# A change to a kernel

A Trainium2 kernel in Tile. Each change is traced through the code before it is run; then its result is given, and at the end why.

## The inputs

From the reference program:

~~~python
kernel_name = 'mk_conv_attn_hybrid_d4_conv_nchw256_a631f3'
~~~

The reference program's inputs, by name, type and shape:

~~~text
x: float32 [2, 256, 32, 32]
L0_conv_Wq: float32 [256, 256]
L0_conv_bq: float32 [256]
L0_conv_Wk: float32 [256, 256]
L0_conv_bk: float32 [256]
L0_conv_Wv: float32 [256, 256]
L0_conv_bv: float32 [256]
L0_conv_Wo: float32 [256, 256]
L0_conv_bo: float32 [256]
L1_conv_gn_w: float32 [256]
L1_conv_gn_b: float32 [256]
L1_conv_w_in: float32 [1536, 256]
L1_conv_w_out: float32 [256, 512]
L1_conv_b_out: float32 [256]
L2_attn_w_qkv: float32 [768, 256]
L2_attn_b_qkv: float32 [768]
L2_attn_rel_pos: float32 [8, 127]
L2_attn_w_out: float32 [256, 256]
L2_attn_b_out: float32 [256]
L2_ffn_Wr: float32 [256, 8]
L2_ffn_br: float32 [8]
L2_ffn_ln_g: float32 [8, 256]
L2_ffn_ln_b: float32 [8, 256]
L2_ffn_W1: float32 [8, 256, 1024]
L2_ffn_b1: float32 [8, 1024]
L2_ffn_W2: float32 [8, 1024, 256]
L2_ffn_b2: float32 [8, 256]
L3_attn_Wt: float32 [256, 32]
L3_attn_Wx: float32 [256, 32]
L3_attn_bh: float32 [32]
L3_attn_Wa: float32 [32, 1]
L3_attn_ba: float32 [1]
L3_ffn_gate_w: float32 [256, 8]
L3_ffn_gate_b: float32 [8]
L3_ffn_W1: float32 [8, 256, 512]
L3_ffn_b1: float32 [8, 512]
L3_ffn_W2: float32 [8, 512, 256]
L3_ffn_b2: float32 [8, 256]
~~~

## The kernel

This version passes the check below. Parts that the changes do not touch are left out, as marked.

~~~python
from contextlib import ExitStack
import numpy as np
import concourse.bacc as bacc
import concourse.bass as bass
import concourse.tile as tile
from concourse import mybir
from concourse._compat import with_exitstack
from concourse.ap import dram_disjoint_views
from concourse.bass_utils import run_bass_kernel_spmd
from concourse.masks import make_identity
F32 = mybir.dt.float32
BF16 = mybir.dt.bfloat16
# ... lines 13 to 17 left out
PSUM = bass.MemoryType.PSUM
P = 128
B, C, N = 2, 256, 1024
T = B * N
NT = T // P
CC = C // P
CH = 512
NCH = T // CH
CHUNKS = NCH * (2 + 4)
WIN = 64
SHIFT = WIN // 2
E = 8
# ... lines 30 to 35 left out
def drain(steps):
    while True:
# ... lines 38 to 41 left out
class Steps:
    def __init__(self, steps):
        self.steps, self.done, self.value = steps, False, None
    def step(self):
        try:
            next(self.steps)
        except StopIteration as end:
            if not self.done:
                self.done, self.value = True, end.value
    def drain(self):
        while not self.done:
# ... lines 53 to 55 left out
class Stack:
    GUARDED = True
    def __init__(self, ctx, tc, ins, out):
        self.tc, self.nc, self.ins, self.out = tc, tc.nc, ins, out
        nc = self.nc
        self.const = ctx.enter_context(tc.tile_pool(name="const", bufs=1))
        self.small = ctx.enter_context(tc.tile_pool(name="small", bufs=4))
        self.ident = self.const.tile([P, P], F32, name="ident")
        make_identity(nc, self.ident)
# ... lines 65 to 82 left out
    def rsqrt(self, var, eps):
        nc = self.nc
        n = var.shape[1]
        every = self.small.tile([P, 4, n], F32, name="rs", tag=f"rs{n}")
# ... lines 87 to 96 left out
    def token_stats(self, mv, src):
        st = self.small.tile([P, 6], F32, name="ln_st")
        self.nc.vector.bn_stats(st, src)
        self.nc.vector.bn_aggr(mv, st)
    def normalise(self, dst, src, mv, eps, scalar=False):
        rs = self.rsqrt(mv[:, :, 1], eps)
        if scalar:
            shift = self.small.tile([P, src.shape[1]], F32, name="nm_shift")
            self.nc.vector.scalar_tensor_tensor(shift, mv[:, :, 0], -1.0, rs, ALU.mult, ALU.mult)
            for i in range(src.shape[1]):
                self.nc.scalar.activation(
                    dst[:, i, :], src[:, i, :], AF.Identity, bias=shift[:, i : i + 1], scale=rs[:, i : i + 1]
                )
            return rs
        for i in range(src.shape[1]):
            self.nc.vector.tensor_scalar(
                dst[:, i, :], src[:, i, :], mv[:, i, 0:1], rs[:, i : i + 1], ALU.subtract, ALU.mult
            )
        return rs
    def norm_again(self, u, var, rs, eps):
# ... lines 117 to 119 left out
        nc.vector.tensor_tensor(again, rs, rs, ALU.mult)
        nc.vector.tensor_tensor(again, again, var, ALU.mult)
        scale = self.rsqrt(again, eps)
        for i in range(n):
            nc.scalar.activation(u[:, i, :], u[:, i, :], AF.Copy, scale=scale[:, i : i + 1])
    def to_channels(self, dst, src, bank):
        nc = self.nc
        for c in range(CC):
            ps = bank(c)
            for k in range(4):
                nc.tensor.transpose(ps[:, k * P : (k + 1) * P], src[:, k, c * P : (c + 1) * P], self.ident)
            if c % 2:
                nc.scalar.copy(dst[:, c, :], ps)
            else:
                nc.vector.tensor_copy(dst[:, c, :], ps)
    def attention(self, chunks, pools):
        nc = self.nc
        p_t, p_o, p_r, sb = pools
        steps = [(c, j) for c in chunks for j in range(c["n"])]
# ... lines 139 to 141 left out
        def score(n):
# ... lines 143 to 145 left out
            for half in range(2):
                part = slice(64 * half, 64 * half + 64)
                nc.tensor.matmul(ps[part, 0, :], lhsT=ka[:, part], rhs=q[0:64, :], start=True, stop=True)
                nc.tensor.matmul(ps[part, 1, :], lhsT=kb[:, part], rhs=q[64:128, :], start=True, stop=True)
# ... lines 150 to 160 left out
        def accumulate(n):
# ... lines 162 to 165 left out
            for r, v in enumerate(c["v"](j)):
                for half in range(2):
                    part = slice(64 * half, 64 * half + 64)
                    nc.tensor.matmul(
                        c["po"][64 * r : 64 * r + 64, half, :], lhsT=v[part, :], rhs=e[part, r, :],
                        start=(j == 0), stop=(j == c["n"] - 1),
                    )
            if j == c["n"] - 1:
                o = sb.tile([P, 2, CH], F32, name="o", bufs=2)
                nc.scalar.copy(o[:, 0, :], c["po"][:, 0, :])
                nc.vector.tensor_copy(o[:, 1, :], c["po"][:, 1, :])
                c["po"] = o
        def divide(c):
# ... lines 179 to 186 left out
            nc.scalar.activation(total, ps, AF.Copy, accum_out=self.added[:, number : number + 1])
# ... lines 188 to 190 left out
            to = c["o"]()
            for half in (slice(0, CH // 2), slice(CH // 2, CH)):
                nc.vector.reciprocal(den[:, half], total[:, half])
                nc.vector.tensor_tensor(to[:, half], o[:, 0, half], den[:, half], ALU.mult)
            nc.gpsimd.tensor_tensor(inverses, inverses, den, ALU.add)
        todo = {}
        later = lambda at, *fs: todo.setdefault(at, []).extend(fs)
        at = 0
        for i, c in enumerate(chunks):
            c["at"] = at
            at += c["n"]
            c["number"] = i
            later(at + 2, lambda c=c: divide(c))
            later(at + c.get("lag", 4), c["finish"])
            for k, extras in c.get("extras", {}).items():
                later(c["at"] + k, *extras)
            if i + 1 < len(chunks):
# ... lines 208 to 214 stand in the diff
                scored += 1
# ... lines 216 to 222 stand in the diff
        sb = ctx.enter_context(self.tc.tile_pool(name="att_sb", bufs=2, side="right"))
        return pool("p_t", 2), pool("p_o", 1), pool("p_r", 2), sb
    def verdict(self):
        nc = self.nc
        tl = lambda name, shape: self.small.tile(shape, F32, name=f"vd_{name}")
        n = self.extremes.shape[1]
        with self.tc.tile_pool(name="vd_ps", bufs=1, space=PSUM) as psum:
            ps = psum.tile([1, n, P], F32, name="ps_vd")
            for r in range(n):
                nc.tensor.transpose(ps[:, r, :], self.extremes[:, r : r + 1], self.ident)
            most = tl("most", [1, n])
            nc.vector.tensor_reduce(most, ps, AX.X, ALU.max)
        ok = tl("ok", [1, n + 1])
        for r, limit in enumerate((2.0**60, 2.0**40, 2.0**40, -(2.0**-60), 20.0)):
# ... lines 237 to 249 left out
    def front(self, xT, weights, tokens, done):
        tc, nc = self.tc, self.nc
        HID = 512
        PAIRS = 4
        with ExitStack() as ctx:
            first = ExitStack()
            pool = lambda on, name, **kw: on.enter_context(tc.tile_pool(name=name, **{"bufs": 1, **kw}))
# ... lines 257 to 260 left out
            w_in, w_out, gn_w, gn_b, b_out = weights()
            wo, bo = self.load(w, "wo", "(c p) o -> p c o", p=P), self.load(w, "bo")
            self.image(xT, 1)
# ... lines 264 to 266 left out
            with ExitStack() as start:
                self.project0(
                    pool(start, "l0_xn"), pool(start, "l0_ps", bufs=4, space=PSUM), xT,
# ... lines 270 to 274 left out
            def output0(t):
                for o in range(CC):
# ... lines 277 to 282 left out
                    x = xT[:, o, t * CH : (t + 1) * CH]
                    nc.vector.scalar_tensor_tensor(x, ps, bo[:, o : o + 1], x, ALU.add, ALU.add)
            def chunk0(t, o):
                def finish():
                    if o == CC - 1:
                        output0(t)
                    if (t, o) == (NCH - 1, CC - 1):
                        first.close()
                        tokens()
                        pools1.append(pool(ctx, "l1_late", side="right"))
                cols = slice(t * CH, (t + 1) * CH)
                return {
                    "prepare": lambda: None,
                    "n": 4 * NT,
                    "q": lambda: q0[:, o, cols],
# ... lines 298 to 301 left out
                    "o": lambda: q0[:, o, cols],
# ... lines 303 to 306 left out
            pools1 = [pool(ctx, "l1_early", side="right")]
            two = pool(ctx, "l1_two", bufs=2, side="right")
            whole = w1.tile([P, P], F32, name="whole")
            nc.gpsimd.memset(whole, 1.0 / C)
            xn, v, oT, q, k = {}, {}, {}, {}, {}
            def norm(b):
                mean, rs = self.group_norm(
                    w1, p_r, xT, b, lambda ps, rows: [
                        nc.tensor.matmul(
                            ps[:, o : o + 1], lhsT=whole, rhs=rows[:, c : c + 1],
                            start=(c == 0), stop=(c == CC - 1),
                        )
                        for o in range(CC) for c in range(CC)
                    ]
                )
                xn[b] = pools1[0].tile([P, CC, N], F32, name="xn")
                for c in range(CC):
                    nc.vector.tensor_scalar(
                        xn[b][:, c, :], xT[:, c, b * N : (b + 1) * N],
                        mean[:, c : c + 1], rs[:, c : c + 1], ALU.subtract, ALU.mult,
                    )
                    nc.vector.tensor_scalar(
                        xn[b][:, c, :], xn[b][:, c, :], gn_w[:, c : c + 1], gn_b[:, c : c + 1],
                        ALU.mult, ALU.add,
                    )
                v[b] = pools1[b].tile([P, N // P, HID], F32, name="v")
            def values(b, i):
                ps = bank()
                for c in range(CC):
                    nc.tensor.matmul(
                        ps, lhsT=xn[b][:, c, i * P : (i + 1) * P], rhs=w_in[:, c, 2 * HID :],
# ... lines 338 to 375 stand in the diff
                    return oT[b][:, pair, cols]
                cols = slice(t * CH, (t + 1) * CH)
# ... lines 378 to 384 stand in the diff
                    "v": lambda j: [v[b][:, j, (2 * pair + r) * 64 : (2 * pair + r + 1) * 64] for r in range(2)],
                    "o": goes_to,
# ... lines 387 to 396 stand in the diff
                        if step < c["n"]:
                            c.setdefault("extras", {}).setdefault(step, []).append(f)
                            break
                        step -= c["n"]
            self.attention(chunks, pools)
    def project0(self, pool, psum, xT, weights, to):
        nc = self.nc
        wq, wk, wv, bq, bk, bv = weights
        q, k, v = to
        group = pool.tile([P, P // 8, 8], F32, name="group")
        nc.gpsimd.memset(group, 1.0 / 8.0)
# ... lines 408 to 413 left out
            fill=0.0, base=7, channel_multiplier=-1,
        )
        group = group.rearrange("p a b -> p (a b)")
        xn = pool.tile([P, CC, T], F32, name="xn")
        def project(weight, o, t):
            ps = psum.tile([P, CH], F32, name="ps_qk", tag="ps_row")
            for c in range(CC):
                nc.tensor.matmul(
                    ps, lhsT=weight[:, c, o * P : (o + 1) * P], rhs=xn[:, c, t * CH : (t + 1) * CH],
                    start=(c == 0), stop=(c == CC - 1),
                )
# ... lines 425 to 432 stand in the diff
                )
                for at in range(b * N, (b + 1) * N, CH):
                    for c in range(CC):
                        nc.vector.tensor_scalar(
                            xn[:, c, at : at + CH], xT[:, c, at : at + CH],
                            mean[:, c : c + 1], rs[:, c : c + 1], ALU.subtract, ALU.mult,
                        )
            for o in range(CC):
                ps = project(wk, o, t)
                for r in range(2):
                    mine, other = (slice(64 * a, 64 * a + 64) for a in (r, 1 - r))
                    to = k[mine, 2 * o + r, cols]
                    if r:
                        nc.scalar.activation(to, ps[mine], AF.Identity, bias=bk[mine, o : o + 1])
                    else:
                        nc.vector.tensor_scalar(to, ps[mine], bk[mine, o : o + 1], None, ALU.add)
                    nc.sync.dma_start(out=k[other, 2 * o + r, cols], in_=to)
            for o in range(CC):
                nc.vector.tensor_scalar(q[:, o, cols], project(wq, o, t), bq[:, o : o + 1], 0.125, ALU.add, ALU.mult)
            for i in range(t * CH // P, (t + 1) * CH // P):
                ps = psum.tile([P, C], F32, name="ps_v", tag="ps_row")
                for c in range(CC):
                    nc.tensor.matmul(
                        ps, lhsT=xn[:, c, i * P : (i + 1) * P], rhs=wv[:, c, :],
# ... lines 457 to 462 left out
    def group_norm(self, pool, psum, xT, b, average):
        nc = self.nc
        st = pool.tile([P, CC, 2, 6], F32, name="gn_st")
        mv = pool.tile([P, CC, 2], F32, name="gn_mv")
        for c in range(CC):
            for k in range(2):
                at = b * N + k * CH
                nc.vector.bn_stats(st[:, c, k, :], xT[:, c, at : at + CH])
            nc.vector.bn_aggr(mv[:, c, :], st[:, c])
        mean, var = self.pool_stats(pool, psum, mv, average)
        return mean, self.rsqrt(var, 1e-5)
    def pool_stats(self, pool, psum, mv, average):
        nc = self.nc
        n = mv.shape[1]
        out = []
        d = pool.tile([P, n], F32, name="gs_d")
        for step in range(2):
            ps = psum.tile([P, n], F32, name="ps_gs", tag="ps_row")
            average(ps, mv[:, :, 0] if step == 0 else d)
            got = pool.tile([P, n], F32, name=f"gs_{step}")
            nc.vector.tensor_copy(got, ps)
            out.append(got)
            if step == 0:
                nc.vector.tensor_tensor(d, mv[:, :, 0], got, ALU.subtract)
                nc.vector.tensor_tensor(d, d, d, ALU.mult)
                nc.vector.tensor_tensor(d, d, mv[:, :, 1], ALU.add)
# ... lines 489 to 495 left out
    def window_attention(self, t, u, uT, weights, amid):
# ... lines 497 to 499 left out
        with ExitStack() as ctx:
            w = ctx.enter_context(tc.tile_pool(name="wa_w", bufs=1))
            sb = ctx.enter_context(tc.tile_pool(name="wa_sb", bufs=2))
            psum = lambda name, bufs: ctx.enter_context(tc.tile_pool(name=name, bufs=bufs, space=PSUM))
            p_mm, p_s, p_av = psum("wa_mm", 2), psum("wa_s", 1), psum("wa_av", 1)
            w_qkv, w_out, b_qk, b_v, b_out = weights
            ps = p_mm.tile([P, C], F32, name="ps_mm")
            for c in range(CC):
                nc.tensor.matmul(
                    ps, lhsT=b_v[:, c : c + 1].to_broadcast([P, P]), rhs=w_out[:, c, :],
                    start=(c == 0), stop=(c == CC - 1),
                )
            nc.vector.tensor_tensor(b_out, b_out, ps, ALU.add)
            for i in range(NT):
                nc.gpsimd.tensor_tensor(t[:, i, :], t[:, i, :], b_out, ALU.add)
# ... lines 515 to 533 left out
            def project(g, part):
                to, first, name = ((q, 0, "qh"), (k, CC, "kh"))[part]
                to[g] = sb.tile([P, CC, CH], F32, name=name)
                for o in range(CC):
                    ps = p_mm.tile([P, CH], F32, name="ps_mm")
                    at = (first + o) * P
                    for c in range(CC):
                        nc.tensor.matmul(
                            ps, lhsT=w_qkv[:, c, at : at + P], rhs=uT[:, c, g * CH : (g + 1) * CH],
                            start=(c == 0), stop=(c == CC - 1),
                        )
                    bias_of = b_qk[:, first + o : first + o + 1]
                    nc.scalar.activation(to[g][:, o, :], ps, AF.Identity, bias=bias_of)
            def value(g):
                for i in range(4 * g, 4 * g + 4):
                    v[i] = sb.tile([P, C], F32, name="va", bufs=9)
                    ps = p_mm.tile([P, C], F32, name="ps_mm")
                    for c in range(CC):
                        nc.tensor.matmul(
                            ps, lhsT=uT[:, c, i * P : (i + 1) * P], rhs=w_qkv[:, c, 2 * C :],
                            start=(c == 0), stop=(c == CC - 1),
                        )
                    nc.scalar.copy(v[i], ps)
            def scores(g):
                s = p_s.tile([P, Q, 4, CC, WIN], F32, name="ps_s")
                for n in range(4):
                    for o in range(CC):
                        for r in range(2):
                            cols = slice(n * P + WIN * r, n * P + WIN * (r + 1))
                            for a in range(Q):
                                rows = slice(D * a, D * (a + 1))
                                nc.tensor.matmul(
                                    s[WIN * r : WIN * (r + 1), a, n, o, :], lhsT=k[g][rows, o, cols],
                                    rhs=q[g][rows, o, cols], start=True, stop=True,
                                )
                for n in range(4):
# ... lines 570 to 572 left out
                    nc.scalar.activation(e[i], s[:, :, n], AF.Exp, scale=float(D) ** -0.5)
                    nc.gpsimd.tensor_tensor(e[i], e[i], of, ALU.mult)
            spare = []
            def free(k=0):
                if not spare:
                    s = p_s.tile([P, Q, 4, CC, WIN], F32, name="ps_s")
                    spare.extend(s[:, a].rearrange("p n o q -> p (n o q)") for a in range(Q))
                spare.append(spare.pop(0))
                return spare[-1]
            outs = {}
            def values(i):
                to = av[:, :, i % 2]
                l, va = e.pop(i), v.pop(i)
                for a in range(Q):
                    for r in range(2):
                        rows = slice(WIN * r, WIN * (r + 1))
                        nc.tensor.matmul(
                            to[D * a : D * (a + 1), r, 1, :], lhsT=self.ones[rows, 0:D],
                            rhs=l[rows, a], start=True, stop=True,
                        )
                for o in range(CC):
                    for a in range(Q):
                        h = o * Q + a
                        for r in range(2):
                            rows = slice(WIN * r, WIN * (r + 1))
                            nc.tensor.matmul(
                                to[D * a : D * (a + 1), r, 0, WIN * o : WIN * (o + 1)],
# ... lines 600 to 603 left out
                nc.vector.reciprocal(rec, turn(to[:, :, 1, :]))
                outs[i] = sb.tile([P, CC, 2, WIN], F32, name="oT")
                nc.vector.tensor_tensor(outs[i], turn(to[:, :, 0, :]), rec, ALU.mult)
            def output(i):
                oT = outs.pop(i)
                ps = p_mm.tile([P, C], F32, name="ps_mm")
                for c in range(CC):
                    nc.tensor.matmul(
                        ps, lhsT=oT[:, c].rearrange("p r q -> p (r q)"), rhs=w_out[:, c, :],
# ... lines 613 to 615 left out
            stages = (lambda g: project(g, 0), lambda g: project(g, 1), scores, value)
            for stage in stages:
                stage(0)
            for i in range(NT):
                values(i)
                if i // 4 + 1 < NCH:
# ... lines 622 to 641 left out
    def tables(self):
# ... lines 643 to 645 left out
        tmp = ctx.enter_context(self.tc.tile_pool(name="dp_tmp", bufs=1))
# ... lines 647 to 657 left out
        self.spare = tl("spare", [P, BOTH])
# ... lines 659 to 661 left out
        before = tmp.tile([P, P], F32, name="dp_before")
# ... lines 663 to 666 left out
        self.before = tl("before_bf", [P, P], BF16)
        nc.vector.tensor_copy(self.before, before)
        W = N // P * E
# ... lines 670 to 673 left out
        same = tmp.tile([W, W + E], F32, name="dp_same")
        nc.vector.tensor_scalar(same, low, 0.0, None, ALU.is_equal)
        later = tmp.tile([W, W + E], F32, name="dp_later")
# ... lines 677 to 702 left out
        ps = bank(1)[:, 0 : 4 * 32 * J].rearrange("p (k j) -> p k j", k=4)
# ... lines 704 to 741 left out
    def dispatch(self, pool, keep, bank, hots, before=None):
# ... lines 743 to 745 left out
        W = NT * E
# ... lines 747 to 749 left out
        ps = bank(0)[0:W, 0:1]
        nc.tensor.matmul(ps, lhsT=chosen, rhs=self.ones_bf[:, 0:1], start=True, stop=True)
        count = tl("count", [W, P], BF16)
        nc.vector.tensor_scalar(count, self.ones_bf[0:W, :], ps, None, ALU.mult)
        ps = bank(1)[:, 0 : W + E]
# ... lines 755 to 761 left out
        n, some, limit, low_at, high_at = (one(x) for x in ("n", "some", "limit", "low_at", "high_at"))
# ... lines 763 to 821 left out
        slot = tl("slot", [P, 2, NT])
# ... lines 823 to 858 left out
        spare, row = tl("spare", [P, all_blocks]), tl("row", [P, all_blocks])
# ... lines 860 to 871 left out
    def experts(self, pools, banks, rows, given, slots, w1, w2, hid, scaled):
# ... lines 873 to 897 left out
        def turn(b):
# ... lines 899 to 902 left out
            xT = sb.tile([P, CC, P], F32, name="xgT")
# ... lines 904 to 923 left out
        def middle(b, n):
# ... lines 925 to 929 left out
            for j in range(CH // P):
                at = CC * hid + n * (CH // P) + j
                cols = slice(j * P, (j + 1) * P)
# ... lines 933 to 1033 left out
    def additive_attention(self, ctx, aa, t, u, light, done):
        tc, nc = self.tc, self.nc
        U, R, J, M = self.UNITS, self.ROWS, self.GROUPS, self.FOURS
        sb = ctx.enter_context(tc.tile_pool(name="aa_sb", bufs=1))
# ... lines 1038 to 1069 left out
        def turn(i, p, a):
# ... lines 1071 to 1073 left out
            for j in range(4):
                nc.tensor.transpose(pt[:, j, :], p[:, (4 * a + j) * P : (4 * a + j + 1) * P], self.ident)
            nc.vector.tensor_copy(turned[i][:, 4 * a : 4 * a + 4, :], pt)
        def values(i, rec):
            b = i // (N // P)
            ptT = turned.pop(i)
            av = p_t.tile([P, 4, P], F32, name="ps_pt").rearrange("p k q -> p (k q)")[:, 0:C]
# ... lines 1081 to 1089 left out
        for n in range(len(groups) + 5):
# ... lines 1091 to 1101 left out
            if i >= 0 and m == 4:
                values(i, soft.pop(i)[1])
                done(i)
# ... lines 1105 to 1121 left out
    def image(self, xT, b):
        nc = self.nc
        for c in range(CC):
            src = self.ins["x"][b, c * P : (c + 1) * P, :]
            nc.sync.dma_start(out=xT[:, c, b * N : (b + 1) * N - SHIFT], in_=src[:, SHIFT:])
            nc.scalar.dma_start(out=xT[:, c, (b + 1) * N - SHIFT : (b + 1) * N], in_=src[:, :SHIFT])
    def run(self):
        tc, nc, ins = self.tc, self.nc, self.ins
        PER = N // P
        with ExitStack() as ctx:
            window = ExitStack()
            xw = window.enter_context(tc.tile_pool(name="wa_in", bufs=1, side="right"))
            with tc.tile_pool(name="xT", bufs=1, side="right") as xp:
                xT = xp.tile([P, CC, T], F32, name="xT")
                self.image(xT, 0)
                have, windows = {}, []
                def weights():
                    windows.extend(self.window_weights(xw))
                    return self.layer1_weights(xp)
                def tokens():
                    tok = ctx.enter_context(tc.tile_pool(name="tok", bufs=1))
                    for name, shape in (
                        ("t", [P, NT, C]), ("u", [P, NT, C]), ("uT", [P, CC, T]), ("mv", [P, 4, NT, 2])
                    ):
                        have[name] = tok.tile(shape, F32, name=name)
                def stats(which, i):
                    self.token_stats(have["mv"][:, which, i], have["t"][:, i])
# ... lines 1149 to 1157 stand in the diff
                    for i in range(tiles.start, tiles.stop):
                        stats(which, i)
                    rs = self.normalise(u[:, tiles], t[:, tiles], mv[:, which, tiles], 1e-5, scalar=True)
# ... lines 1161 to 1177 stand in the diff
            aa = self.additive_weights(ctx.enter_context(tc.tile_pool(name="aa_w", bufs=1)))
            enter = lambda on, name, **kw: on.enter_context(tc.tile_pool(name=name, **{"bufs": 1, **kw}))
            def in_turn(pool, tag, n):
                return lambda k=0: pool.tile([P, CH], F32, name=f"bk_{tag}", tag=tag, bufs=n)
            keep = [[enter(ctx, f"keep{layer}{b}") for b in range(B)] for layer in range(2)]
            lists = enter(ctx, "lists")
            routers = []
            for weight, bias in (("wr", "br"), ("gate_w", "gate_b")):
                pool = enter(ctx, f"w_{weight}")
                routers.append((self.router(pool, weight), self.load_row(pool, bias)))
            shape = [2 * T + BOTH * P, C]
            rows = [[tc.dram_tile([N, C], F32, name=f"rows{b}") for b in range(B)]]
            given = [[tc.dram_tile(shape, F32, name=f"given{b}") for b in range(B)]]
            all_rows, all_given = tc.dram_tile([T, C], F32, name="rows"), tc.dram_tile(shape, F32, name="given")
            rows.insert(0, [all_rows[b * N : (b + 1) * N] for b in range(B)])
            top = [[keep[layer][b].tile([P, 2, PER], F32, name="top") for b in range(B)] for layer in range(2)]
            def ready(layer, b, bank, before=None):
                mine = slice(b * PER, (b + 1) * PER)
                wr, br = routers[layer]
                if layer == 0:
                    found = norms(1, b, bank)
                    yield
                    self.norm_again(u[:, mine], *found, 1e-5)
                for g in range(2 * b, 2 * b + 2):
                    if layer == 1:
                        norm(3, g, bank)
# ... lines 1204 to 1219 left out
            ahead = Steps(ready(0, 0, bank))
            def amid(i, of, free):
                if i < NT - 5:
                    now["bank"] = of
                    if i >= PER:
# ... lines 1225 to 1243 left out
            def prepare(b, bank, of, bufs, *queues):
                for i in range(b * PER, (b + 1) * PER):
                    self.combine(of.tile([P, 2, C], F32, name="yt", bufs=bufs), t[:, i], all_given[b * 2 * N : (b + 1) * 2 * N], top[0][b], i - b * PER, queues)
                    stats(2, i)
                    yield
                for g in range(2 * b, 2 * b + 2):
                    norm(2, g, bank)
# ... lines 1251 to 1253 left out
            def end(b, bank, of):
                for i in range(PER):
                    y = uT.rearrange("p c (a d) -> p (c a) d", d=CH)[:, i].rearrange("p (k c) -> p k c", k=2)
                    self.combine(y, t[:, b * PER + i], given[0][b], top[1][b], i, (nc.sync, nc.scalar))
# ... lines 1258 to 1261 left out
                    for c in range(CC):
                        ps = bank()
                        for k in range(4):
                            nc.tensor.transpose(
                                ps[:, k * P : (k + 1) * P], t[:, b * PER + i - 3 + k, c * P : (c + 1) * P],
                                self.ident,
                            )
                        y = of.tile([P, CH], F32, name="y_f", bufs=4)
                        nc.scalar.copy(y, ps)
                        to = self.out[b, c * P : (c + 1) * P, :]
                        n = min(CH, N - SHIFT - at)
                        nc.sync.dma_start(out=to[:, at + SHIFT : at + SHIFT + n], in_=y[:, :n])
                        if n < CH:
                            nc.scalar.dma_start(out=to[:, : CH - n], in_=y[:, n:])
            with ExitStack() as side:
# ... lines 1277 to 1281 left out
                wp = enter(weights, "ex_w2", bufs=2, side="right")
                other = Steps(ready(0, 1, bank, ahead))
                second = Steps(mixture(
                    0, wp, lambda b: rows[0][0] if b < SURE else all_rows, all_given, BOTH, lambda b: (ahead if b < SURE else other).value
                ))
                for k in range(2 * BLOCKS + 3):
                    if k > 1:
                        other.step()
                    if k == 2 * SURE - 5:
                        other.drain()
                        self.extreme(other.value[4][:, 0, 0:1])
# ... lines 1293 to 1299 stand in the diff
                bank = banks["h"]
                then = Steps(prepare(1, bank, sb, 3, nc.sync, nc.sync))
                routed = Steps(ready(1, 0, bank))
                first = None
                for n in self.additive_attention(
                    ad, aa, t, u, lambda n: half - 14 <= n < half + 20, lambda i: stats(3, i)
                ):
                    if n < half - 2:
                        if n % 2 == 0:
                            second.step()
                        if n > half - 15:
# ... lines 1311 to 1316 left out
                    elif n > half + 4 and not routed.done:
                        routed.step()
                    elif routed.done:
# ... lines 1320 to 1323 left out
            with ExitStack() as side:
                bank = in_turn(enter(side, "side_ps2", space=PSUM), "m", 3)
                other = Steps(ready(1, 1, bank))
                while not other.done:
# ... lines 1328 to 1331 left out
                ending = Steps(end(0, bank, of))
                for _ in third(1, other.value, enter(side, "ex_w4", bufs=5)):
                    ending.step()
                ending.drain()
                drain(end(1, bank, of))
            weights.close()
class General(Stack):
    GUARDED = False
    def front(self, xT, weights, tokens, done):
        self.image(xT, 1)
        self.layer0(xT)
# ... lines 1343 to 1350 stand in the diff
        def scan(chunk):
            q, k = chunk["q"](), chunk["k"]()
            nk = k.shape[1]
            nm = self.small.tile([P, 4], F32, name="nm")
            for s in range(4):
                m = self.small.tile([P, nk // CH], F32, name="m", tag=f"m{nk}")
                for j in range(nk // CH):
                    ps = p_s.tile([P, CH], F32, name="ps_scan")
                    nc.tensor.matmul(
                        ps, lhsT=q[0:64, s * P : (s + 1) * P], rhs=k[0:64, j * CH : (j + 1) * CH],
                        start=True, stop=True,
# ... lines 1362 to 1365 left out
        def row(chunk, nm):
            q = chunk["q"]()
            ps = p_r.tile([P, CH], F32, name="ps_row")
            for s in range(4):
                nc.tensor.transpose(ps[0:1, s * P : (s + 1) * P], nm[:, s : s + 1], self.ident)
            nc.vector.tensor_copy(q[64:65, :], ps[0:1, :])
        def weigh(chunk, after):
# ... lines 1373 to 1375 left out
            ready = []
            def accumulate():
                i, e = ready.pop(0)
                nc.tensor.matmul(po, lhsT=v(i), rhs=e, start=(i == 0), stop=(i == n - 1))
            for i in range(n):
# ... lines 1381 to 1384 left out
                ready.append((i, e))
# ... lines 1386 to 1389 left out
            while ready:
# ... lines 1391 to 1395 left out
        chunks[0]["prepare"]()
        nm = scan(chunks[0])
        row(chunks[0], nm)
        for i, chunk in enumerate(chunks):
            after = lambda: None
            if i + 1 < len(chunks):
                new = chunks[i + 1]
# ... lines 1403 to 1406 left out
    def attention_pools(self, ctx):
        pool = lambda name, bufs: ctx.enter_context(self.tc.tile_pool(name=name, bufs=bufs, space=PSUM))
        sb = ctx.enter_context(self.tc.tile_pool(name="att_sb", bufs=2))
        return pool("p_s", 3), pool("p_t", 2), pool("p_o", 2), pool("p_r", 1), sb
    def layer0(self, xT):
        tc, nc = self.tc, self.nc
        with ExitStack() as ctx:
            w = ctx.enter_context(tc.tile_pool(name="l0_w", bufs=1))
            big = ctx.enter_context(tc.tile_pool(name="l0_big", bufs=1))
# ... lines 1416 to 1424 left out
            with tc.tile_pool(name="l0_xn", bufs=1) as xp, tc.tile_pool(
                name="l0_ps", bufs=4, space=PSUM
            ) as psum:
# ... lines 1428 to 1438 left out
                st = xp.tile([P, CC * B, 2, 6], F32, name="gn_st")
                mv = xp.tile([P, CC * B, 2], F32, name="gn_mv")
                for c in range(CC):
                    for b in range(B):
                        for k in range(2):
                            at = b * N + k * CH
                            nc.vector.bn_stats(st[:, c * B + b, k, :], xT[:, c, at : at + CH])
                        nc.vector.bn_aggr(mv[:, c * B + b, :], st[:, c * B + b])
                mean, var = self.pool_stats(xp, psum, mv, lambda ps, r: nc.tensor.matmul(
                    ps, lhsT=group, rhs=r, start=True, stop=True))
                rs = self.rsqrt(var, 1e-5)
                xn = xp.tile([P, CC, T], F32, name="xn")
                for c in range(CC):
                    for b in range(B):
                        j = c * B + b
                        nc.vector.tensor_scalar(
                            xn[:, c, b * N : (b + 1) * N], xT[:, c, b * N : (b + 1) * N],
                            mean[:, j : j + 1], rs[:, j : j + 1], ALU.subtract, ALU.mult,
                        )
                for weight, bias, to, scale in ((wk, bk, kT, 1.0), (wq, bq, qT, 0.125)):
                    for o in range(CC):
                        for t in range(NCH):
                            ps = psum.tile([P, CH], F32, name="ps_qk", tag="ps_row")
                            for c in range(CC):
                                nc.tensor.matmul(
                                    ps, lhsT=weight[:, c, o * P : (o + 1) * P],
                                    rhs=xn[:, c, t * CH : (t + 1) * CH],
                                    start=(c == 0), stop=(c == CC - 1),
                                )
                            for r in range(2):
                                at = (2 * o + r) * T + t * CH
                                half = slice(64 * r, 64 * r + 64)
                                nc.vector.tensor_scalar(
                                    to[0:64, at : at + CH], ps[half, :], bias[half, o : o + 1],
                                    scale, ALU.add, ALU.mult,
                                )
                for i in range(NT):
                    ps = psum.tile([P, C], F32, name="ps_v", tag="ps_row")
                    for c in range(CC):
                        nc.tensor.matmul(
                            ps, lhsT=xn[:, c, i * P : (i + 1) * P], rhs=wv[:, c, :],
# ... lines 1480 to 1488 left out
            def output(t):
                for o in range(CC):
# ... lines 1491 to 1496 left out
                    x = xT[:, o, t * CH : (t + 1) * CH]
                    nc.vector.scalar_tensor_tensor(x, ps, bo[:, o : o + 1], x, ALU.add, ALU.add)
            def chunk(t, h):
                def prepare():
                    if h == 0:
                        outs[t] = sb.tile([P, CC, CH], F32, name="oT")
# ... lines 1503 to 1511 left out
            self.attention([chunk(t, h) for t in range(NCH) for h in range(4)], pools)
    def layer1(self, xT, w_in, w_out, gn_w, gn_b, b_out):
        tc, nc = self.tc, self.nc
        HEADS, HID = 8, 512
        with ExitStack() as ctx:
            w = ctx.enter_context(tc.tile_pool(name="l1_w", bufs=1))
            big = ctx.enter_context(tc.tile_pool(name="l1_big", bufs=1))
            qk = ctx.enter_context(tc.tile_pool(name="l1_qk", bufs=3))
            whole = w.tile([P, P], F32, name="whole")
            nc.gpsimd.memset(whole, 1.0 / C)
            pools = self.attention_pools(ctx)
            p_r = pools[3]
            st = w.tile([P, CC * B, 2, 6], F32, name="gn_st")
            mv = w.tile([P, CC * B, 2], F32, name="gn_mv")
            for c in range(CC):
                for b in range(B):
                    for k in range(2):
                        at = b * N + k * CH
                        nc.vector.bn_stats(st[:, c * B + b, k, :], xT[:, c, at : at + CH])
                    nc.vector.bn_aggr(mv[:, c * B + b, :], st[:, c * B + b])
            def average(ps, rows):
                for o in range(CC):
                    for c in range(CC):
                        nc.tensor.matmul(
                            ps[:, o * B : (o + 1) * B], lhsT=whole, rhs=rows[:, c * B : (c + 1) * B],
                            start=(c == 0), stop=(c == CC - 1),
                        )
            mean, var = self.pool_stats(w, p_r, mv, average)
            rs = self.rsqrt(var, 1e-5)
            xn, v, oT, q, k = {}, {}, {}, {}, {}
            def image(b):
                xn[b] = big.tile([P, CC, N], F32, name="xn", bufs=2)
                for c in range(CC):
                    j = c * B + b
                    nc.vector.tensor_scalar(
                        xn[b][:, c, :], xT[:, c, b * N : (b + 1) * N],
                        mean[:, j : j + 1], rs[:, j : j + 1], ALU.subtract, ALU.mult,
# ... lines 1549 to 1554 left out
                oT[b] = big.tile([P, HID // P, N], F32, name="oT")
# ... lines 1556 to 1564 left out
            def heads(b, pair):
                for part, to, scale in ((0, q, 0.125), (1, k, 1.0)):
                    for r in range(2):
                        to[b, 2 * pair + r] = qk.tile([65, N], F32, name="qh" if part == 0 else "kh")
                    for t in range(N // CH):
                        ps = p_r.tile([P, CH], F32, name="ps_row")
                        for c in range(CC):
                            at = part * HID + pair * P
                            nc.tensor.matmul(
                                ps, lhsT=w_in[:, c, at : at + P], rhs=xn[b][:, c, t * CH : (t + 1) * CH],
                                start=(c == 0), stop=(c == CC - 1),
                            )
                        for r in range(2):
                            nc.scalar.activation(
                                to[b, 2 * pair + r][0:64, t * CH : (t + 1) * CH],
                                ps[64 * r : 64 * r + 64, :], AF.Copy, scale=scale,
                            )
                for r in range(2):
                    nc.gpsimd.memset(k[b, 2 * pair + r][64:65, :], 1.0)
# ... lines 1584 to 1595 left out
            def chunk(b, h, t):
# ... lines 1597 to 1601 left out
                cols = slice(t * CH, (t + 1) * CH)
# ... lines 1603 to 1615 left out
    def window_attention(self, t, u, uT, weights, amid):
        tc, nc = self.tc, self.nc
        H, D = 8, 32
        with ExitStack() as ctx:
            w = ctx.enter_context(tc.tile_pool(name="wa_w", bufs=1))
            sb = ctx.enter_context(tc.tile_pool(name="wa_sb", bufs=2))
            psum = lambda name, bufs: ctx.enter_context(tc.tile_pool(name=name, bufs=bufs, space=PSUM))
            p_mm, p_s, p_pt, p_av = psum("wa_mm", 2), psum("wa_s", 2), psum("wa_pt", 1), psum("wa_av", 2)
            w_qkv = self.load(w, "w_qkv", "(c p) o -> p c o", p=P)
            w_out = self.load(w, "wa_w_out", "(c p) o -> p c o", p=P)
            b_qk = self.load(w, "b_qk")
            b_v, b_out = self.load_row(w, "b_v"), self.load_row(w, "wa_b_out")
# ... lines 1628 to 1644 left out
            def project(g):
                q[g] = sb.tile([D, H, CH], F32, name="qh")
                k[g] = sb.tile([D, H, CH], F32, name="kh")
                for o in range(2 * CC):
                    ps = p_mm.tile([P, CH], F32, name="ps_mm")
                    for c in range(CC):
                        nc.tensor.matmul(
                            ps, lhsT=w_qkv[:, c, o * P : (o + 1) * P], rhs=uT[:, c, g * CH : (g + 1) * CH],
                            start=(c == 0), stop=(c == CC - 1),
                        )
                    for r in range(4):
                        to = (q if o < CC else k)[g][:, (o % CC) * 4 + r, :]
                        rows = slice(D * r, D * (r + 1))
                        if r % 2:
                            nc.scalar.activation(to, ps[rows, :], AF.Identity, bias=b_qk[rows, o : o + 1])
                        else:
                            nc.vector.tensor_scalar(to, ps[rows, :], b_qk[rows, o : o + 1], None, ALU.add)
            def scores(i):
# ... lines 1663 to 1678 left out
                for h in range(H):
                    for r in range(2):
                        cols = slice(at + WIN * r, at + WIN * (r + 1))
# ... lines 1682 to 1695 left out
            def values(i):
# ... lines 1697 to 1710 left out
                tr = p_mm.tile([P, CC, P], F32, name="ps_mm")
                for c in range(CC):
                    nc.tensor.transpose(tr[:, c, :], o[:, c * P : (c + 1) * P], self.ident)
                oT = sb.tile([P, CC, P], F32, name="oT")
# ... lines 1715 to 1812 left out
~~~

## The check

Each version is built for the chip and then run in the instruction-level simulator with its race detector on. The run must end, and the outputs must be finite and agree with the reference within bounds. A version can fail by a data race, a semaphore race, a deadlock, NaN or inf, wrong values, a read of memory that it has not written, or a refusal by the build. The simulator fills memory that was never written with NaN and refuses most reads of bytes that still belong to an earlier tile. Tile gives a tile its slot at its first write; tiles of one tag take their slots in the order in which the code first writes them, while other ready work may be reordered; a deadlock over slots is found when the kernel is built.

## Change 1, to the kernel above

~~~diff
--- before.py
+++ after.py
@@ -208,7 +208,8 @@
                 later(at - 4, chunks[i + 1]["prepare"])
         chunks[0]["prepare"]()
         scored = 0
-        for n in range(at + 5):
+        n = 0
+        while n < at or todo:
             ahead = 2 if 0 < n < at and steps[n][1] == 0 else 1
             while scored < min(n + ahead + 1, at):
                 score(scored)
@@ -216,7 +217,9 @@
             if n < at:
                 accumulate(n)
             for f in todo.pop(n, []):
-                f()
+                for i, g in enumerate(f() or []):
+                    later(n + 1 + i, g)
+            n += 1
         nc.vector.tensor_reduce(self.extremes[:, 1:2], inverses, AX.X, ALU.max)
     def attention_pools(self, ctx):
         pool = lambda name, bufs: ctx.enter_context(self.tc.tile_pool(name=name, bufs=bufs, space=PSUM))
@@ -338,38 +341,51 @@
                         start=(c == 0), stop=(c == CC - 1),
                     )
                 nc.scalar.copy(v[b][:, i, :], ps)
-            def heads(b, pair):
-                for part, to, scale in ((0, q, 0.125), (1, k, 1.0)):
-                    to[b, pair] = two.tile([P, N], F32, name="qh" if part == 0 else "kh")
-                    for t in range(N // CH):
-                        ps = bank()
-                        for c in range(CC):
-                            at = part * HID + pair * P
-                            nc.tensor.matmul(
-                                ps, lhsT=w_in[:, c, at : at + P], rhs=xn[b][:, c, t * CH : (t + 1) * CH],
-                                start=(c == 0), stop=(c == CC - 1),
-                            )
-                        nc.scalar.activation(to[b, pair][:, t * CH : (t + 1) * CH], ps, AF.Copy, scale=scale)
-            def output1(b):
-                for t in range(N // CH):
-                    for o in range(CC):
-                        ps = bank()
-                        for c in range(PAIRS):
-                            nc.tensor.matmul(
-                                ps, lhsT=w_out[:, c, o * P : (o + 1) * P],
-                                rhs=oT[b][:, c, t * CH : (t + 1) * CH],
-                                start=(c == 0), stop=(c == PAIRS - 1),
-                            )
-                        x = xT[:, o, b * N + t * CH : b * N + (t + 1) * CH]
-                        nc.vector.scalar_tensor_tensor(x, ps, b_out[:, o : o + 1], x, ALU.add, ALU.add)
+            def project(b, pair, part, t, to):
+                ps = bank()
+                for c in range(CC):
+                    at = part * HID + pair * P
+                    nc.tensor.matmul(
+                        ps, lhsT=w_in[:, c, at : at + P], rhs=xn[b][:, c, t * CH : (t + 1) * CH],
+                        start=(c == 0), stop=(c == CC - 1),
+                    )
+                nc.scalar.activation(to, ps, AF.Copy, scale=1.0 if part else 0.125)
+            spare = []
+            def heads(b, pair, t):
+                for i in (t,) if b else range(0 if t else N // CH):
+                    q[b, pair, i] = two.tile([P, CH], F32, name="qh", bufs=4)
+                    project(b, pair, 0, i, q[b, pair, i])
+                if t:
+                    return
+                if b and pair >= 2:
+                    if not spare:
+                        spare.append(pools1[0].tile([P, N // P, HID], F32, name="v"))
+                    at = (pair - 2) * (N // CH)
+                    k[b, pair] = spare[0][:, at : at + N // CH, :].rearrange("p a d -> p (a d)")
+                else:
+                    k[b, pair] = two.tile([P, N], F32, name="kh")
+                for i in range(N // CH):
+                    project(b, pair, 1, i, k[b, pair][:, i * CH : (i + 1) * CH])
+            def output1(b, t, o):
+                ps = bank()
+                for c in range(PAIRS):
+                    nc.tensor.matmul(
+                        ps, lhsT=w_out[:, c, o * P : (o + 1) * P], rhs=oT[b][:, c, t * CH : (t + 1) * CH],
+                        start=(c == 0), stop=(c == PAIRS - 1),
+                    )
+                x = xT[:, o, b * N + t * CH : b * N + (t + 1) * CH]
+                nc.vector.scalar_tensor_tensor(x, ps, b_out[:, o : o + 1], x, ALU.add, ALU.add)
             def chunk1(b, pair, t):
                 def prepare():
-                    if t == 0 and pair:
-                        heads(b, pair)
+                    if pair or t:
+                        heads(b, pair, t)
                 def finish():
-                    if pair == PAIRS - 1 and t == N // CH - 1:
-                        output1(b)
-                        done(b, bank)
+                    if pair == PAIRS - 1 and (b or t):
+                        follow = []
+                        for i in (t,) if b else (0, 1):
+                            follow += [lambda i=i, o=o: output1(b, i, o) for o in range(CC)]
+                            follow += done(b * (N // CH) + i, bank)
+                        return follow
                 def goes_to():
                     if b not in oT:
                         oT[b] = pools1[1].tile([P, PAIRS, N], F32, name="oT")
@@ -378,7 +394,7 @@
                 return {
                     "prepare": prepare,
                     "n": N // P,
-                    "q": lambda: q[b, pair][:, cols],
+                    "q": lambda: q[b, pair, t],
                     "k": lambda j: [
                         k[b, pair][64 * r : 64 * r + 64, j * P : (j + 1) * P] for r in range(2)
                     ],
@@ -387,10 +403,11 @@
                     "finish": finish,
                 }
             chunks = [chunk0(t, o) for t in range(NCH) for o in range(CC)]
-            chunks += [chunk1(b, p, t) for b in range(B) for p in range(PAIRS) for t in range(N // CH)]
+            chunks += [chunk1(0, p, t) for p in range(PAIRS) for t in range(N // CH)]
+            chunks += [chunk1(1, p, t) for t in range(N // CH) for p in range(PAIRS)]
             for b, at, first_step, apart in ((0, NCH, 8, 4), (1, NCH * CC + 5, N // P - 2, 1)):
                 ready = [lambda b=b: norm(b), *(lambda b=b, i=i: values(b, i) for i in range(N // P))]
-                ready += [lambda: None, lambda b=b: heads(b, 0)]
+                ready += [lambda: None, lambda b=b: heads(b, 0, 0)]
                 for i, f in enumerate(ready):
                     step = first_step + apart * i
                     for c in chunks[at:]:
@@ -425,8 +442,8 @@
             return ps
         for t in range(NCH):
             cols = slice(t * CH, (t + 1) * CH)
-            if t % 2 == 0:
-                b = t * CH // N
+            if t < B:
+                b = t
                 mean, rs = self.group_norm(
                     pool, psum, xT, b,
                     lambda ps, rows: nc.tensor.matmul(ps, lhsT=group, rhs=rows, start=True, stop=True),
@@ -1149,9 +1166,8 @@
                 def norm(which, g, bank):
                     tiles = slice(4 * g, 4 * g + 4)
                     t, u, uT, mv = (have[n] for n in ("t", "u", "uT", "mv"))
-                    rs = self.normalise(u[:, tiles], t[:, tiles], mv[:, which, tiles], 1e-5)
+                    self.normalise(u[:, tiles], t[:, tiles], mv[:, which, tiles], 1e-5, scalar=which == 0)
                     self.to_channels(uT[:, :, g * CH : (g + 1) * CH], u[:, tiles], bank)
-                    return mv[:, which, tiles, 1], rs
                 def norms(which, b, bank):
                     tiles = slice(b * PER, (b + 1) * PER)
                     t, u, uT, mv = (have[n] for n in ("t", "u", "uT", "mv"))
@@ -1161,17 +1177,18 @@
                     for g in range(tiles.start // 4, tiles.stop // 4):
                         self.to_channels(uT[:, :, g * CH : (g + 1) * CH], u[:, 4 * g : 4 * g + 4], bank)
                     return mv[:, which, tiles, 1], rs
-                def done(b, bank):
-                    for i in range(b * PER, (b + 1) * PER):
-                        ps = bank(0)[:, 0:C].rearrange("p (c d) -> p c d", c=CC)
-                        for c in range(CC):
-                            nc.tensor.transpose(ps[:, c, :], xT[:, c, i * P : (i + 1) * P], self.ident)
-                        to = have["t"][:, i, :].rearrange("p (c d) -> p c d", c=CC)
-                        if i % 2:
-                            nc.scalar.copy(to, ps)
-                        else:
-                            nc.vector.tensor_copy(to, ps)
-                    norms(0, b, bank)
+                def token(i, bank):
+                    ps = bank(0)[:, 0:C].rearrange("p (c d) -> p c d", c=CC)
+                    for c in range(CC):
+                        nc.tensor.transpose(ps[:, c, :], xT[:, c, i * P : (i + 1) * P], self.ident)
+                    to = have["t"][:, i, :].rearrange("p (c d) -> p c d", c=CC)
+                    if i % 2:
+                        nc.scalar.copy(to, ps)
+                    else:
+                        nc.vector.tensor_copy(to, ps)
+                    stats(0, i)
+                def done(g, bank):
+                    return [*(lambda i=i: token(i, bank) for i in range(4 * g, 4 * g + 4)), lambda: norm(0, g, bank)]
                 self.front(xT, weights, tokens, done)
                 t, u, uT = (have[n] for n in ("t", "u", "uT"))
                 self.tables()
@@ -1293,7 +1310,7 @@
                         inv.close()
                     second.step()
                 for k, _ in enumerate(prepare(0, bank, enter(side, "outputs2"), PER, nc.sync, nc.scalar)):
-                    if k >= PER:
+                    if k == 2 or k >= PER:
                         second.step()
             with ExitStack() as ad:
                 half = PER * self.FOURS
@@ -1343,8 +1360,9 @@
         self.layer1(xT, *weights())
         tokens()
         with self.tc.tile_pool(name="tok_ps", bufs=4, space=PSUM) as psum:
-            for b in range(B):
-                done(b, lambda k: psum.tile([P, CH], F32, name="tr"))
+            for g in range(NCH):
+                for f in done(g, lambda k: psum.tile([P, CH], F32, name="tr")):
+                    f()
     def attention(self, chunks, pools):
         nc = self.nc
         p_s, p_t, p_o, p_r, sb = pools
~~~

### Trace

1. The hunks in order.
- Attention loop: `while n < at or todo`; lists returned by `f()` are queued at `n + 1 + i`.
- `project`, `heads`, `output1` are split. `qh` becomes [P, 512] with `bufs=4`; `kh` stays [P, 1024] in `two` (2 slots); image 1, pairs 2 and 3, put k into a `spare` tile named "v" in `pools1[0]` (`l1_early`, 1 slot). `finish` returns follow-up work.
- `"q"` is now `q[b, pair, t]`.
- Image 1 chunks run t-major; the extras call `heads(b, 0, 0)`.
- `project0`: group norm at `t < B` with `b = t`.
- `norm` uses `scalar=which == 0` and returns nothing.
- `done(g, bank)` returns four `token` calls and `norm(0, g, bank)`.
- One more `second.step()` at `k == 2`.
- `General.front` runs `done` per group.

2. Step numbers. The eight layer 0 chunks have `n = 4 * NT = 64`, steps 0 to 511. Layer 1 chunk m (0 to 15) has n = 8 and starts at S(m) = 512 + 8m, so `at` ends at 640. Chunks 0 to 7 are image 0 with pair m // 2, t = m % 2. Chunks 8 to 11 are image 1, t = 0, pairs 0 to 3; chunks 12 to 15 are t = 1. `prepare` of m runs at S(m) - 4, `divide` at S(m) + 10, `finish` at S(m) + 12 under the default lag. With `ahead` 2 on a chunk's first step, the score of S(m) is traced at S(m) - 1, after `prepare`.

3. Does the loop end? Follow-ups are queued at `n + 1 + i`, strictly ahead, and `n` rises by one, so each key is popped. The last `finish` (m = 15, step 644) queues 2 + 5 = 7 items at 645 to 651, then `todo` is empty. A follow-up that returned a non-iterable would break `enumerate(f() or [])`: `output1`, `token`, `norm`, `values`, `heads` and `divide` print no return value, `lambda: None` gives None. The tail of `output0` is a bare statement.

4. Extras for image 1. `chunks[13:]` begins at m = 5, S = 552. Item i lands at 558 + i: `norm(1)` at 558, `values(1, 0..7)` at 559 to 566, `heads(1, 0, 0)` at 568. `xn[1]` reuses the single "xn" slot; the last reader of `xn[0]` is `heads(0, 3, 0)` at S(6) - 4 = 556, before 558. `heads(0, pair, 1)` has `range(0)` and `if t: return`, so it does nothing.

5. `qh` slots. Image 0 allocates numbers 0 to 7, (pair, i) in order; image 1 allocates 8 at 568, 9 at 580, 10 at 588, 11 at 596, then 12 to 15 at S(m) - 4 for m = 12 to 15. Number j waits for j - 4. Number 4 and 5 at 540 follow chunks 0 and 1, scored by 527. Numbers 6, 7 at 556 follow chunks 2, 3, done by 543. Number 8 follows chunk 4 (done by 551), 9 follows chunk 5, 12 at 604 follows chunk 8 (done by 583), 15 at 628 follows chunk 11 (done by 607). Every release precedes the write. For t = 1, pair 0, `if pair or t` makes `q[1, 0, 1]`, so each key exists.

6. `kh` slots. k[0, 0..3] as before. k[1, 0] at 568 replaces k[0, 2], last scored by 559. k[1, 1] at 580 replaces k[0, 3], whose last score (step 575) is traced by 574. No later "kh" tile exists, so both survive to chunks 12 and 13.

7. Can the `spare` tile deadlock on the "v" slot? `v[0] = pools1[0].tile(..., name="v")` holds that slot, read by `accumulate` of chunk 7 up to step 575. `spare` is first written at S(10) - 4 = 588. `v[1]` lives in `pools1[1]`. The shape is equal, so the pool does not grow. Pair 2 takes `[:, 0:2, :]`, pair 3 `[:, 2:4, :]`, each 2 x 512 = 1024 contiguous columns, fully written by the two `project` calls at 588 and 596 before the first scores at 591 and 599. Rows 4 to 7 are never read.

8. `oT` slot. `oT[1]` shares the one "oT" slot of `pools1[1]` with `oT[0]`. Its first write is `divide` of chunk 8 at 586. `finish` of chunk 7 at 580 queues 14 items: 581, 582 `output1(0, 0, o)`; 583 to 586 tokens 0 to 3; 587 `norm(0, 0)`; 588, 589 `output1(0, 1, o)`. So readers of `oT[0]` are traced at 588 and 589, after the write of `oT[1]` at 586. Before the change all of `output1(0)` ran at 580. Does the code order close a cycle? The `tensor_tensor(to[:, half], ...)` of step 586 waits for the release of `oT[0]`, which needs the matmuls of 588 and 589. Those need a `bank()` tile. If `bank()` draws on `p_r` (2 slots, first written in code order), the preceding tiles are those of `norm(0, 0)`, `project` at 588, the token at 586 and the `ps` of `divide`. The `ps` of `divide` is released by the copy into `total`; tokens, `to_channels` and `project` evacuate without touching `oT[1]`. The `spare` write at 588 needs only `v[0]` released. None depends on the blocked multiply, and the scheduler may move other ready work past it. The next `divide`, at 594, is traced after 589, so `o`, `total` and `den` slots held by chunk 8 block only later work. No cycle appears in the printed lines. The definition of `bank` and any `lag` are left out.

9. Data order of outputs. `finish` of chunk 11 (step 612) follows its `divide` at 610, so all four pairs of `oT[1][:, :, 0:512]` are written; group 2 covers xT columns 1024 to 1535, tokens 8 to 11. Chunk 15 gives group 3. Each list puts both `output1` calls before the tokens, and `stats(0, i)` before `norm(0, g)`. `norm(1)` read image 1 of xT at 558, before these updates.

10. `project0`. t = 0 normalises xn columns 0 to 1023 and reads 0 to 511; t = 1 normalises 1024 to 2047 and reads 512 to 1023; t = 2, 3 read image 1. `self.image(xT, 1)` is traced earlier. The "gn" tiles have one slot each and their image 0 readers finish in trip 0.

11. `norm` with `scalar`. `nm_shift` is [P, 4] under the same tag as the [P, 8] use, sized to the maximum; `rsqrt` gets tag `rs4`. Identity with `[P, 1]` bias and scale pointers is a form ScalarE takes. The printed callers `norm(3, ...)` and `norm(2, ...)` discard the result; `ready` uses `norms`. SBUF: `qh` stays 4 x 2 KiB = 8 KiB.

12. The extra `second.step()`. `step` catches `StopIteration`, so a surplus call is harmless; it moves expert work earlier between `combine` calls. `mixture`, `combine` and the DRAM tracking are left out. The `General` hunk runs the same list in order.

13. Weighing. No certain fault was found. The riskiest new access is the late read of `oT[0]` at 588 and 589 against the `oT[1]` write at 586, where a slot deadlock is possible if code order binds; the `bank()` chain does not pass through that write, and `nc.scalar.activation(total, ps, ...)` frees the bank of `divide` first. A deadlock ranks first among the risks, the extra `second.step()` next. The forecast is a pass.

Verdict before the run: it passes the check (chance of passing: 66 in 100).

### Result

The version passed the check. It also gave the right result on a Trainium2 chip.

## Why change 1 passed

A near version deadlocked:

~~~text
DeadlockException: Deadlock detected!
Tile xn_7557 (needed by I-7558, InstTensorScalarPtr from kernel.py::327) is waiting for a slot of tag 'xn' (without tag= or offset=, a tile's tag is its name) of pool 'l1_early' (bufs=1); all of that tag's slots are held by xn_3707.
If the tiles on a line above must be live at the same time, raise bufs= for their tag or give some of them another tag.
  line 1826, in kernel: with tile.TileContext(nc) as tc:
~~~

From that version to this one:

~~~diff
--- before.py
+++ after.py
@@ -353,6 +353,7 @@
             spare = []
             def heads(b, pair, t):
-                q[b, pair, t] = two.tile([P, CH], F32, name="qh")
-                project(b, pair, 0, t, q[b, pair, t])
+                for i in (t,) if b else range(0 if t else N // CH):
+                    q[b, pair, i] = two.tile([P, CH], F32, name="qh", bufs=4)
+                    project(b, pair, 0, i, q[b, pair, i])
                 if t:
                     return
~~~

The message names the single "xn" slot of `l1_early`. `norm(1)` is traced at step 558 (512 + 5 x 8 + 6) and writes `xn[1]`, which needs `xn[0]` released. The line `for i in (t,) if b else range(0 if t else N // CH)` projects both q halves of image 0 at t = 0 and none at t = 1. The last reader of `xn[0]` is therefore `heads(0, 3, 0)` at 556.

The near version projected q per chunk, so `heads(0, 3, 1)` read `xn[0]` at 564, after 558. That matches the message: I-7558, a `tensor_scalar`, waits for `xn_7557` while `xn_3707` holds the slot. The message does not name the rest of the cycle. Likely `values(1, i)` from 559 take the `bank()` slots and need `xn[1]`, while the projection at 564 gets its bank only after them; `bank` is not printed.

The rule comes from the check and the message: tiles of one tag are first written in code order, and a slot passes on only after its holder's last reader. The build found that deadlock, so the near version gave no program. `bufs=4` holds the q tiles made early; a smaller count with this loop is not run.

The trace in hindsight. The forecast was right. Step 4 decided it: the last read of `xn[0]` at 556 precedes `norm(1)` at 558. Step 2 gave a wrong reason: "With `ahead` 2 on a chunk's first step"; the score of S(m) is traced at S(m) - 1 with `ahead` 1. The other step numbers recount correctly. Step 13 ranked `oT` as riskiest and omitted "xn", where the near version deadlocked. Steps 8 and 13 rested on the left-out `bank`, `lag` and body of `divide`; step 12 on the left-out `mixture` and `combine`. The passing build settles the `oT` slot doubt, and the check and the chip result show no harm from the extra `second.step()`.

To carry over. When a change splits or delays work that reads a tile of a one-slot tag, number the step of its last reader and of the next tile's first write. If the reader comes later, check whether it needs a slot of another tag that consumers of the new tile take first.
